# Reordering of the chunk schedules on the Tensor, Scalar and Vector engines, with the RMS-scaled rows moved into the GELU scratch buffer

A Trainium2 kernel in raw Bass, reviewed for correctness before it was run.

## The reference

~~~python
import numpy as np
import jax
import jax.numpy as jnp
def _softmax(x, axis=-1):
    return jax.nn.softmax(x, axis=axis)
def _gelu(x):
    return jax.nn.gelu(x, approximate=True)
def _silu(x):
    return jax.nn.silu(x)
def _sigmoid(x):
    return jax.nn.sigmoid(x)
def _layernorm(x, axis=-1, eps=1e-05):
    m = jnp.mean(x, axis=axis, keepdims=True)
    v = jnp.var(x, axis=axis, keepdims=True)
    return (x - m) / jnp.sqrt(v + eps)
def _scatter_add(tgt, idx, src, axis=0):
    return tgt.at[idx].add(src)
def _segment_sum(src, seg, n):
    return jax.ops.segment_sum(src, seg, n)
kernel_name = 'mk_seq_preln_d1_jaxref_r4_49629d'
def setup_inputs(seed: int=0):
    np.random.seed(seed)
    _w = jnp.asarray
    def _L0_attn_setup():
        import jax, jax.numpy as jnp
        import numpy as np
        B, S, D, H, DFF = (4, 512, 256, 16, 1024)
        HD = D // H
        def rmsnorm(x, scale, eps=1e-06):
            var = jnp.mean(jnp.square(x), axis=-1, keepdims=True)
            return x * jax.lax.rsqrt(var + eps) * scale
        def gdn_attention(x, wq, bq, wk, bk, wv, bv, wbeta, bbeta, wo, bo):
            b, s, _ = x.shape
            q = (x @ wq + bq).reshape(b, s, H, HD)
            k = (x @ wk + bk).reshape(b, s, H, HD)
            v = (x @ wv + bv).reshape(b, s, H, HD)
            k = k / (jnp.linalg.norm(k, axis=-1, keepdims=True) + 1e-06)
            beta = jax.nn.sigmoid(x @ wbeta + bbeta)[..., None]
            q = jnp.transpose(q, (1, 0, 2, 3))
            k = jnp.transpose(k, (1, 0, 2, 3))
            v = jnp.transpose(v, (1, 0, 2, 3))
            beta = jnp.transpose(beta, (1, 0, 2, 3))
            def _step(Sm, inputs):
                q_t, k_t, v_t, beta_t = inputs
                Sk = jnp.einsum('bhde,bhe->bhd', Sm, k_t)
                delta = v_t - Sk
                Sm = Sm + beta_t[..., None] * jnp.einsum('bhd,bhe->bhde', delta, k_t)
                o_t = jnp.einsum('bhde,bhe->bhd', Sm, q_t)
                return (Sm, o_t)
            S0 = jnp.zeros((b, H, HD, HD), x.dtype)
            _, outputs = jax.lax.scan(_step, S0, (q, k, v, beta))
            outputs = jnp.transpose(outputs, (1, 0, 2, 3)).reshape(b, s, D)
            return outputs @ wo + bo
        key = jax.random.key(seed)
        ks = jax.random.split(key, 16)
        s = 1.0 / np.sqrt(D)
        inp = {'x': jax.random.normal(ks[0], (B, S, D), jnp.float32), 'wq': jax.random.normal(ks[1], (D, D), jnp.float32) * s, 'bq': jnp.zeros((D,), jnp.float32), 'wk': jax.random.normal(ks[2], (D, D), jnp.float32) * s, 'bk': jnp.zeros((D,), jnp.float32), 'wv': jax.random.normal(ks[3], (D, D), jnp.float32) * s, 'bv': jnp.zeros((D,), jnp.float32), 'wbeta': jax.random.normal(ks[4], (D, H), jnp.float32) * s, 'bbeta': jnp.zeros((H,), jnp.float32), 'wo': jax.random.normal(ks[5], (D, D), jnp.float32) * s, 'bo': jnp.zeros((D,), jnp.float32), 'w1': jax.random.normal(ks[6], (D, DFF), jnp.float32) * s, 'b1': jnp.zeros((DFF,), jnp.float32), 'w2': jax.random.normal(ks[7], (DFF, D), jnp.float32) * (1.0 / np.sqrt(DFF)), 'b2': jnp.zeros((D,), jnp.float32), 'ln1_scale': jnp.ones((D,), jnp.float32), 'ln2_scale': jnp.ones((D,), jnp.float32)}
        return inp
    _L0_attn_in = _L0_attn_setup()
    def _L0_ffn_setup():
        import jax, jax.numpy as jnp
        import numpy as np
        R = 64
        key = jax.random.key(seed)
        k1, k2, k3 = jax.random.split(key, 3)
        B, S, D_IN, D_OUT = (8, 1024, 256, 256)
        x = jax.random.normal(k1, (B, S, D_IN), dtype=jnp.float32)
        weight = jax.random.normal(k2, (D_OUT, D_IN), dtype=jnp.float32) * (1.0 / np.sqrt(D_IN))
        disha = jax.random.normal(k3, (R, D_OUT), dtype=jnp.float32) * 0.01
        return {'x': x, 'weight': weight, 'disha': disha}
    _L0_ffn_in = _L0_ffn_setup()
    _d = {'L0_attn_x': _L0_attn_in['x'], 'L0_attn_wq': _L0_attn_in['wq'], 'L0_attn_bq': _L0_attn_in['bq'], 'L0_attn_wk': _L0_attn_in['wk'], 'L0_attn_bk': _L0_attn_in['bk'], 'L0_attn_wv': _L0_attn_in['wv'], 'L0_attn_bv': _L0_attn_in['bv'], 'L0_attn_wbeta': _L0_attn_in['wbeta'], 'L0_attn_bbeta': _L0_attn_in['bbeta'], 'L0_attn_wo': _L0_attn_in['wo'], 'L0_attn_bo': _L0_attn_in['bo'], 'L0_attn_w1': _L0_attn_in['w1'], 'L0_attn_b1': _L0_attn_in['b1'], 'L0_attn_w2': _L0_attn_in['w2'], 'L0_attn_b2': _L0_attn_in['b2'], 'L0_attn_ln1_scale': _L0_attn_in['ln1_scale'], 'L0_attn_ln2_scale': _L0_attn_in['ln2_scale'], 'L0_ffn_weight': _L0_ffn_in['weight'], 'L0_ffn_disha': _L0_ffn_in['disha']}
    _x0 = _d['L0_attn_x']
    _d['L0_attn_x'] = jax.random.normal(jax.random.fold_in(jax.random.key(seed), 1), (16, 512, 256), dtype=_x0.dtype)
    del _x0
    return _d
def reference(L0_attn_x, L0_attn_wq, L0_attn_bq, L0_attn_wk, L0_attn_bk, L0_attn_wv, L0_attn_bv, L0_attn_wbeta, L0_attn_bbeta, L0_attn_wo, L0_attn_bo, L0_attn_w1, L0_attn_b1, L0_attn_w2, L0_attn_b2, L0_attn_ln1_scale, L0_attn_ln2_scale, L0_ffn_weight, L0_ffn_disha):
    def _L0_attn_ref(x, wq, bq, wk, bk, wv, bv, wbeta, bbeta, wo, bo, w1, b1, w2, b2, ln1_scale, ln2_scale):
        import jax, jax.numpy as jnp
        import numpy as np
        B, S, D, H, DFF = (4, 512, 256, 16, 1024)
        HD = D // H
        def rmsnorm(x, scale, eps=1e-06):
            var = jnp.mean(jnp.square(x), axis=-1, keepdims=True)
            return x * jax.lax.rsqrt(var + eps) * scale
        def gdn_attention(x, wq, bq, wk, bk, wv, bv, wbeta, bbeta, wo, bo):
            b, s, _ = x.shape
            q = (x @ wq + bq).reshape(b, s, H, HD)
            k = (x @ wk + bk).reshape(b, s, H, HD)
            v = (x @ wv + bv).reshape(b, s, H, HD)
            k = k / (jnp.linalg.norm(k, axis=-1, keepdims=True) + 1e-06)
            beta = jax.nn.sigmoid(x @ wbeta + bbeta)[..., None]
            q = jnp.transpose(q, (1, 0, 2, 3))
            k = jnp.transpose(k, (1, 0, 2, 3))
            v = jnp.transpose(v, (1, 0, 2, 3))
            beta = jnp.transpose(beta, (1, 0, 2, 3))
            def _step(Sm, inputs):
                q_t, k_t, v_t, beta_t = inputs
                Sk = jnp.einsum('bhde,bhe->bhd', Sm, k_t)
                delta = v_t - Sk
                Sm = Sm + beta_t[..., None] * jnp.einsum('bhd,bhe->bhde', delta, k_t)
                o_t = jnp.einsum('bhde,bhe->bhd', Sm, q_t)
                return (Sm, o_t)
            S0 = jnp.zeros((b, H, HD, HD), x.dtype)
            _, outputs = jax.lax.scan(_step, S0, (q, k, v, beta))
            outputs = jnp.transpose(outputs, (1, 0, 2, 3)).reshape(b, s, D)
            return outputs @ wo + bo
        residual = x
        h = rmsnorm(x, ln1_scale)
        h = gdn_attention(h, wq, bq, wk, bk, wv, bv, wbeta, bbeta, wo, bo)
        x = h + residual
        residual = x
        h = rmsnorm(x, ln2_scale)
        h = jax.nn.gelu(h @ w1 + b1) @ w2 + b2
        return h + residual
    def _L0_ffn_ref(x, weight, disha):
        import jax, jax.numpy as jnp
        import numpy as np
        R = 64
        result = jnp.einsum('bsd,od->bso', x, weight)
        r = disha.shape[0]
        pooled = x.reshape(*x.shape[:-1], x.shape[-1] // r, r).sum(axis=-2)
        return result + pooled @ disha
    x = L0_attn_x
    x = x + _L0_attn_ref(_layernorm(x, axis=-1), L0_attn_wq, L0_attn_bq, L0_attn_wk, L0_attn_bk, L0_attn_wv, L0_attn_bv, L0_attn_wbeta, L0_attn_bbeta, L0_attn_wo, L0_attn_bo, L0_attn_w1, L0_attn_b1, L0_attn_w2, L0_attn_b2, L0_attn_ln1_scale, L0_attn_ln2_scale)
    x = x + _L0_ffn_ref(_layernorm(x, axis=-1), L0_ffn_weight, L0_ffn_disha)
    return x
_drawn_inputs = setup_inputs
def setup_inputs(seed=0):
    import zlib
    import numpy as np
    out = dict(_drawn_inputs(seed))
    spreads = {'L0_attn_bq': (0.0, 0.1),
     'L0_attn_bk': (0.0, 0.1),
     'L0_attn_bv': (0.0, 0.1),
     'L0_attn_bbeta': (0.0, 0.311),
     'L0_attn_bo': (0.0, 0.29),
     'L0_attn_b1': (0.0, 0.432),
     'L0_attn_b2': (0.0, 0.268),
     'L0_attn_ln1_scale': (1.0, 0.2),
     'L0_attn_ln2_scale': (1.0, 0.2)}
    factors = {}
    for name, (base, spread) in spreads.items():
        noise = np.random.default_rng([zlib.crc32(name.encode()), seed]).standard_normal(out[name].shape)
        drawn = base * np.exp(spread * noise) if base else spread * noise
        out[name] = jnp.asarray(drawn.astype(out[name].dtype))
    for name, factor in factors.items():
        out[name] = (out[name] * factor).astype(out[name].dtype)
    return out
~~~

## The kernel before

This version passed the check below.

Parts that the change does not touch are left out, as marked.

~~~python
from contextlib import ExitStack
import concourse.bass as bass
from concourse import mybir
F32 = mybir.dt.float32
F16 = mybir.dt.float16
ALU = mybir.AluOpType
ACT = mybir.ActivationFunctionType
P = 128
B, S, D, H, FF = 16, 512, 256, 16, 1024
E = D // H
C = 32
CHUNKS = S // C
G4 = 4
BG = B // G4
KT = D // P
MT = FF // P
Q4 = 4
HH = 2
UN = BG * KT * HH
LN = B * KT * HH
SEL = P // LN
Q2 = Q4 // SEL
RH = G4 // 2
HN = RH * P
EPS_LN, EPS_RMS, EPS_K = 1e-5, 1e-6, 1e-6
R64 = 64
assert LN * SEL == P and BG * C == P and Q4 * C == P
class Rota:
    def __init__(self, banks, filled, act_read, dve_read, phases, done):
        self.banks, self.sems = banks, (filled, act_read, dve_read)
        self.done = done
        self.at, self.per = {}, {}
        kinds = [list(phases.values())[-1][-1][1]] * len(banks)
        for ph, fills in phases.items():
            counts = [[0, 0, 0] for _ in banks]
            for i, (name, kind) in enumerate(fills):
                b = i % len(banks)
                self.at[name] = (ph, b, tuple(counts[b]), kinds[b], kind)
                counts[b][0] += 1
# ... lines 40 to 73 left out
def gated_delta_block(nc, A):
    x, out = A["L0_attn_x"], A["out"]
    ctx = ExitStack()
    with ctx:
        def sb(name, shape, dt=F32):
            return ctx.enter_context(nc.sbuf_tensor(name, shape, dt))
        def sem(name):
            return ctx.enter_context(nc.semaphore(name))
# ... lines 82 to 133 left out
        kj = sb("kj", [P, 2, BG * KT, C], F16)
        tblk = sb("tblk", [P, 2, UN, Q4, C], F16)
        bw = 2 * BG * KT * P
        def head_blocks(name):
            flat = sb(name, [P, HH * (bw + E)], F16)
            blocks = flat[:, 0:HH * bw].rearrange("p (h z u n) -> p h z u n", h=HH, z=2, n=P)
            diag = flat[:, :].rearrange("p (h w) -> p h w", h=HH)[:, :, 0:bw].rearrange("p h (v n) -> p h v n", n=P)
            return flat, blocks, diag
        kjb_flat, kjb, kjb_diag = head_blocks("kjb")
        ub_flat, ub, ub_diag = head_blocks("ub")
        of = sb("of", [P, 2, G4, KT, P], F16)
        xd = sb("xd", [P, 2, G4, D])
        rsd, nmr = sb("rsd", [P, 2, G4]), sb("nmr", [P, 2, G4])
        x1 = sb("x1", [P, G4, D])
        ssq, sdr, rdr = sb("ssq", [P, G4]), sb("sdr", [P, G4]), sb("rdr", [P, G4])
        hd = sb("hd", [P, 2, KT, B * C], F16)
        ge = sb("ge", [P, 2, 2, HN])
        gg = sb("gg", [P, 2, MT, HN], F16)
        mv2, sdy, rdy = sb("mv2", [P, G4, 2]), sb("sdy", [P, G4]), sb("rdy", [P, G4])
        bn6d = sb("bn6d", [P, G4, 6])
        ps = [ctx.enter_context(nc.psum_tensor(f"ps{i}", [P, 512], F32)) for i in range(8)]
        state, ubank, xbank = ps[0], ps[1], [ps[2], ps[3]]
        wa_loaded, wb_loaded = sem("wa_loaded"), sem("wb_loaded")
        setup_pool, setup_act = sem("setup_pool"), sem("setup_act")
        setup_dve, setup_pe = sem("setup_dve"), sem("setup_pe")
        x_loaded, stats_ready, sd1_ready = sem("x_loaded"), sem("stats_ready"), sem("sd1_ready")
        ms_ready, sd2_ready, hs_ready = sem("ms_ready"), sem("sd2_ready"), sem("hs_ready")
        rn_ready, knhi_ready = sem("rn_ready"), sem("knhi_ready")
        kn_split, kblk_ready, beta_ready = sem("kn_split"), sem("kblk_ready"), sem("beta_ready")
        phi_ready, p_ready = sem("phi_ready"), sem("p_ready")
# ... lines 164 to 203 left out
        def tokens(ap, c, b):
            return ap.rearrange("(r b) t d -> b t r d", b=BG)[b, bass.ds(c * C, C), :, :]
        def mm3(out_, lh, rh, first, last=True, skip=False):
            passes = ((0, 0), (0, 1), (1, 0))
            for n, (a, b) in enumerate(passes):
# ... lines 209 to 211 left out
        def turn64(out_, in_, hp):
            if hp.start == 0:
                return nc.tensor.transpose(out_[hp], in_, ident[hp, hp])
            return nc.tensor.matmul(out_[hp], in_, ident[hp, hp], start=True, stop=True)
        def sp_load_a(sp, c, first=False):
            if not first:
                sp.wait_ge(*ra.on_filled("hT1", c - 1))
# ... lines 219 to 230 left out
        def pe_turn(pe, a):
            for h in range(2):
                n = f"hT{h}"
                pe.wait_ge(hs_ready, a * G4 + (h + 1) * RH)
                pe.wait_ge(*ra.on_free(n, a))
                for r in range(RH):
# ... lines 237 to 330 left out
        def pe_u(pe, c, r):
# ... lines 332 to 342 left out
            ins.then_inc(u_filled, 1)
        def pe_s_and_o(pe, c, k, r):
            pe.wait_ge(ublk_ready, c * G4 + r + 1)
            pe.wait_ge(p_ready, c * G4 + r + 1)
# ... lines 347 to 354 left out
            for b in range(BG):
                for g in range(KT):
                    for hh in range(HH):
                        s = (b * KT + g) * 2 * C + C
                        ins = mm3(xbank[r % 2][:, s:s + C], lambda z: ub[:, hh, z, b * KT + g, :],
                                  lambda z: pt[:, z, k, g, r * BG + b, hh, :], False, True, True)
            ins.then_inc(o_filled, 1)
        def add_row(out_, which):
            nc.tensor.matmul(out_, ones_row[:, :], bias_rows[:, 0, which, :], start=True, stop=False)
            nc.tensor.matmul(out_, ones_row[:, :], bias_rows[:, 1, which, :], start=False, stop=False)
        def pe_out_proj(pe, d, h):
            n = f"x1{h}"
            pe.wait_ge(o_ready, d * G4 + (h + 1) * RH)
            pe.wait_ge(*rd.on_free(n, d))
            for r in range(RH):
                add_row(rd.bank(n)[:, r * D:(r + 1) * D], 0)
                for t in range(KT):
                    ins = mm3(rd.bank(n)[:, r * D:(r + 1) * D], lambda z: of[:, z, h * RH + r, t, :],
                              lambda z: wo[:, z, t, :], False, t == KT - 1)
            ins.then_inc(rd.filled(n), 1)
        def pe_turn_d(pe, d, tag, ready):
            for h in range(2):
                n = f"{tag}{h}"
                pe.wait_ge(ready, d * G4 + (h + 1) * RH)
                pe.wait_ge(*rd.on_free(n, d))
                for r in range(RH):
                    for t in range(KT):
                        s = (r * KT + t) * P
                        ins = nc.tensor.transpose(rd.bank(n)[:, s:s + P], x1[:, h * RH + r, t * P:(t + 1) * P],
                                                  ident[:, :])
                ins.then_inc(rd.filled(n), 1)
        def pe_w1(pe, d, h, fills):
            pe.wait_ge(*rd.on_dve(f"h1{h}", d))
            for m2 in fills:
                n = f"w1{h}{m2}"
                pe.wait_ge(*rd.on_free(n, d))
                for j in range(2):
                    m = m2 * 2 + j
                    for t in range(KT):
                        ins = mm3(rd.bank(n)[:, j * HN:(j + 1) * HN], lambda z: w1[:, z, t, m * P:(m + 1) * P],
                                  lambda z: hd[:, z, t, h * HN:(h + 1) * HN], t == 0, t == KT - 1)
                ins.then_inc(rd.filled(n), 1)
        def pe_w2(pe, d, h, r, half):
            n = f"w2{h}"
            if r == 0 and half == 0:
                pe.wait_ge(*rd.on_free(n, d))
                pe.wait_ge(gl_ready[h], d * 4 + 4)
# ... lines 402 to 408 left out
        def pe_ffn(pe, d):
            for h in range(2):
                n = f"ff{h}"
                pe.wait_ge(*rd.on_dve(f"h2{h}", d))
                pe.wait_ge(*rd.on_free(n, d))
                for r in range(RH):
                    s = (h * RH + r) * P
                    for t in range(KT):
                        ins = mm3(rd.bank(n)[:, r * D:(r + 1) * D], lambda z: hd[:, z, t, s:s + P],
                                  lambda z: wffn[:, z, t, :], t == 0, t == KT - 1)
                ins.then_inc(rd.filled(n), 1)
        def pe_chunk(pe, c, k, t=True, a=True, d=True, o=True):
            if a:
                pe_project(pe, c + 1, "k")
                pe_project(pe, c + 1, "q")
            if o:
                pe_turn_d(pe, c - 2, "h2", hs2_ready)
            if a:
                pe_norms(pe, c + 1)
                pe_project(pe, c + 1, "v")
                pe_norms_back(pe, c + 1)
            if o:
                pe_ffn(pe, c - 2)
            if a:
                pe_beta(pe, c + 1)
            if d:
                pe_out_proj(pe, c - 1, 0)
                pe_out_proj(pe, c - 1, 1)
            if a:
                pe_gram(pe, c + 1, 0)
            if d:
                pe_turn_d(pe, c - 1, "h1", hs1_ready)
            if a:
                pe_gram(pe, c + 1, 1)
            if d:
                pe_w1(pe, c - 1, 0, [0])
            if a:
                pe_gram(pe, c + 1, 2)
            if d:
                pe_w1(pe, c - 1, 0, [1])
            if a:
                pe_gram(pe, c + 1, 3)
            if d:
                pe_w1(pe, c - 1, 0, [2])
            pe_ksqs(pe, c, k, 0)
            if d:
                pe_w1(pe, c - 1, 0, [3])
            if a:
                pe_lanes(pe, c + 1, [0, 1])
# ... lines 458 to 462 left out
            if d:
                pe_w2(pe, c - 1, 0, 0, 0)
            pe_u(pe, c, 0)
            if d:
                pe_w2(pe, c - 1, 0, 0, 1)
            pe_s_and_o(pe, c, k, 0)
            pe_u(pe, c, 1)
            if d:
                pe_w2(pe, c - 1, 0, 1, 0)
            pe_ksqs(pe, c, k, 2)
            if d:
                pe_w2(pe, c - 1, 0, 1, 1)
            pe_s_and_o(pe, c, k, 1)
            pe_u(pe, c, 2)
            if d:
                pe_w1(pe, c - 1, 1, [0, 1])
            pe_ksqs(pe, c, k, 3)
            if d:
                pe_w1(pe, c - 1, 1, [2, 3])
            pe_s_and_o(pe, c, k, 2)
            pe_u(pe, c, 3)
            if d:
                pe_w2(pe, c - 1, 1, 0, 0)
                pe_w2(pe, c - 1, 1, 0, 1)
            pe_s_and_o(pe, c, k, 3)
            if t:
                pe_turn(pe, c + 2)
            if d:
                pe_w2(pe, c - 1, 1, 1, 0)
                pe_w2(pe, c - 1, 1, 1, 1)
        def row_halves(bank):
            return bank[:, :].rearrange("p (r t n) -> p t r n", r=RH, t=KT)
        def col_halves(tile, z, h):
            return tile[:, z, :, h * HN:(h + 1) * HN].rearrange("p t (r n) -> p t r n", r=RH)
        def act_norm1(act, a):
            act.wait_ge(stats_ready, a + 1)
            nc.scalar.activation(sd1[:, :], mv[:, :, 1], ACT.Sqrt, bias=eps_ln[:, 0:1]).then_inc(sd1_ready, 1)
# ... lines 500 to 542 left out
        def act_keys_high(act, a, k):
            for g in range(KT):
                act.wait_ge(*ra.on_dve(f"kr{g}", a))
                nc.scalar.activation(kq[:, 0, k, 0, g, :], kraw[:, g, :], ACT.Copy).then_inc(knhi_ready, 1)
        def act_gram(act, a, r):
            for g in range(KT):
                n = f"G{r}{g}"
# ... lines 550 to 552 left out
                nc.scalar.activation(dst[:, r * BG:(r + 1) * BG, g, :, :], src,
                                     ACT.Copy).then_inc(ra.act_read(n), 1)
        def act_p_high(act, a, k, r):
            act.wait_ge(*ra.on_dve(f"G{r}0", a))
            act.wait_ge(*ra.on_dve(f"G{r}1", a))
# ... lines 558 to 594 left out
        def act_o(act, c, r, d):
            act.wait_ge(o_filled, c * G4 + r + 1)
            if d:
                act.wait_ge(*rd.on_filled(f"x1{r // RH}", c - 1))
            src = xbank[r % 2][:, :].rearrange("p (b g s) -> p g b s", b=BG, g=KT)[:, :, :, C:2 * C]
            dst = of[:, 0, r, :, :].rearrange("p g (b t) -> p g b t", b=BG)
            nc.scalar.activation(dst, src, ACT.Copy).then_inc(oh_ready, 1)
        def act_layer_norm(act, d, k):
            act.wait_ge(xd_loaded, d * (16 * BG) + 16 * BG)
# ... lines 604 to 607 left out
        def act_squares(act, d):
            for r in range(G4):
                act.wait_ge(*rd.on_dve(f"x1{r // RH}", d))
                nc.scalar.activation(ge[:, r // 2, r % 2, :], x1[:, r, :], ACT.Square,
                                     accum_out=ssq[:, r:r + 1]).then_inc(ssq_ready, 1)
# ... lines 613 to 615 left out
        def act_turned_d(act, d, tag):
            for h in range(2):
                n = f"{tag}{h}"
                act.wait_ge(*rd.on_filled(n, d))
                nc.scalar.activation(col_halves(hd, 0, h), row_halves(rd.bank(n)),
                                     ACT.Copy).then_inc(rd.act_read(n), 1)
        def act_gelu(act, d, h, fills):
            for m2 in fills:
                n = f"w1{h}{m2}"
# ... lines 625 to 639 left out
        def act_chunk(act, c, k, t=True, a=True, d=True, o=True):
# ... lines 641 to 647 left out
            if o:
                act_turned_d(act, c - 2, "h2")
            if a:
                act_norms(act, c + 1)
                act_values(act, c + 1, 1 - k)
            if d:
                act_layer_norm(act, c - 1, 1 - k)
            if a:
                act_keys_high(act, c + 1, 1 - k)
                act_beta(act, c + 1)
            if d:
                act_squares(act, c - 1)
            if a:
                act_tanh(act, c + 1)
                act_gram(act, c + 1, 0)
            if d:
                act_turned_d(act, c - 1, "h1")
            if a:
                act_p_high(act, c + 1, 1 - k, 0)
                act_gram(act, c + 1, 1)
            if d:
                act_gelu(act, c - 1, 0, [0])
            if a:
                act_p_high(act, c + 1, 1 - k, 1)
                act_gram(act, c + 1, 2)
            if d:
                act_gelu(act, c - 1, 0, [1])
            if a:
                act_p_high(act, c + 1, 1 - k, 2)
                act_gram(act, c + 1, 3)
            if d:
                act_gelu(act, c - 1, 0, [2])
            if a:
                act_p_high(act, c + 1, 1 - k, 3)
            act_r(act, c, 0)
            if d:
                act_gelu(act, c - 1, 0, [3])
            if a:
                act_lanes(act, c + 1)
            act_r(act, c, 1)
            act_t(act, c)
            act_t_blocks(act, c, 0)
            act_u(act, c, 0)
            act_t_blocks(act, c, 1)
            act_o(act, c, 0, d)
            act_u(act, c, 1)
            act_t_blocks(act, c, 2)
            act_r(act, c, 2)
            act_o(act, c, 1, d)
            act_u(act, c, 2)
            if d:
                act_gelu(act, c - 1, 1, [0, 1])
            act_t_blocks(act, c, 3)
            act_r(act, c, 3)
            if d:
                act_gelu(act, c - 1, 1, [2, 3])
            if t:
                act_norm1(act, c + 2)
            act_o(act, c, 2, d)
            act_u(act, c, 3)
            if t:
                act_norm2(act, c + 2)
            act_o(act, c, 3, d)
            if t:
                act_turned(act, c + 2)
        V = nc.vector
        def dve_keep_norm(dve, n, k, d):
# ... lines 715 to 717 left out
            V.scalar_tensor_tensor(out=nmr[:, k, :], in0=mv[:, :, 0], scalar=-1.0, in1=rstd[:, :],
                                   op0=ALU.mult, op1=ALU.mult).then_inc(dve_step, own.one())
            dve.wait_ge(dve_step, own.n)
        def dve_norm1(dve, a):
# ... lines 722 to 728 left out
        def dve_norm2(dve, a):
            dve.wait_ge(sd1_ready, a + 1)
            V.reciprocal(rstd[:, :], sd1[:, :]).then_inc(dve_step, own.one())
            dve.wait_ge(dve_step, own.n)
            V.tensor_tensor(ms[:, :], mv[:, :, 1], rstd[:, :], ALU.mult).then_inc(dve_step, own.one())
            dve.wait_ge(dve_step, own.n)
            V.tensor_tensor(ms[:, :], ms[:, :], rstd[:, :], ALU.mult).then_inc(dve_step, own.one())
            dve.wait_ge(dve_step, own.n)
            V.tensor_scalar(ms[:, :], ms[:, :], EPS_RMS, None, ALU.add).then_inc(ms_ready, 1)
        def dve_norm3(dve, a):
            dve.wait_ge(sd2_ready, a + 1)
            V.reciprocal(rr[:, :], sd2[:, :]).then_inc(dve_step, own.one())
            dve.wait_ge(dve_step, own.n)
            V.tensor_tensor(rr[:, :], rr[:, :], rstd[:, :], ALU.mult).then_inc(dve_step, own.one())
            dve.wait_ge(dve_step, own.n)
            for r in range(G4):
                V.tensor_scalar(xa[:, r, :], xa[:, r, :], mv[:, r, 0:1], rr[:, r:r + 1],
                                ALU.subtract, ALU.mult).then_inc(hs_ready, 1)
        def dve_turned(dve, a):
            for h in range(2):
# ... lines 749 to 759 left out
        def dve_norms(dve, a):
            for g in range(KT):
                dve.wait_ge(*ra.on_act(f"ks{g}", a))
            V.tensor_scalar(sdk[:, :, :], sdk[:, :, :], EPS_K, None, ALU.add).then_inc(dve_step, own.one())
            dve.wait_ge(dve_step, own.n)
            V.reciprocal(rnk[:, :, :], sdk[:, :, :]).then_inc(dve_step, own.one())
# ... lines 766 to 769 left out
        def dve_beta(dve, a):
            dve.wait_ge(tanh_ready, a + 1)
            V.tensor_scalar(beta_f[:, :], beta_f[:, :], 0.5, 0.5, ALU.mult, ALU.add).then_inc(dve_step, own.one())
            dve.wait_ge(dve_step, own.n)
            V.transpose(beta_t[:, :, :].rearrange("p b t -> p (b t)"), beta_f[:, :]).then_inc(dve_step, own.one())
            dve.wait_ge(dve_step, own.n)
            V.tensor_copy(beta_j[:, :].rearrange("p (b g) -> p b g", g=KT * HH),
                          beta_t[:, :, 0:KT * HH]).then_inc(beta_ready, 1)
        def dve_keys(dve, a):
            for g in range(KT):
                n = f"kr{g}"
                dve.wait_ge(*ra.on_filled(n, a))
                V.tensor_tensor(kraw[:, g, :], kraw[:, g, :], ra.bank(n)[:, :], ALU.mult).then_inc(ra.dve_read(n), 1)
        def dve_keys_low(dve, a, k):
            dve.wait_ge(knhi_ready, a * KT + KT)
            V.tensor_tensor(kq[:, 1, k, 0, :, :], kraw[:, :, :], kq[:, 0, k, 0, :, :],
                            ALU.subtract).then_inc(kn_split, 1)
            dve.wait_ge(kn_split, a + 1)
        def dve_key_blocks(dve, a, k, r, first=False):
            if not (first and r < 2):
                dve.wait_ge(*ra.on_filled(f"G{(r - 2) % G4}1", a if r >= 2 else a - 1))
            for z in range(2):
                src = kq[:, z, k, :, :, r * P:(r + 1) * P].rearrange("p w g (b t) -> p w g b t", b=BG)
                for hh in range(HH):
                    V.tensor_scalar(kqm[:, r % 2, z, :, hh, :, :].rearrange("p (g b) w t -> p w g b t", g=KT), src,
                                    par_col[:, hh:hh + 1], None, ALU.mult)
            if not (first and r == 0):
                dve.wait_ge(*ra.on_filled(f"G{(r - 1) % G4}1", a if r else a - 1))
            src = kq[:, :, k, 0, :, r * P:(r + 1) * P].rearrange("p z g (b t) -> p z g b t", b=BG)
            for q in range(Q4):
                ins = V.tensor_scalar(kblk[:, :, :, q, :].rearrange("p z (g b) t -> p z g b t", g=KT), src,
                                      quad_col[:, q:q + 1], None, ALU.mult)
            ins.then_inc(kblk_ready, 1)
        def dve_p_mask(dve, a, r):
            dve.wait_ge(p_ready, a * G4 + r)
            for g in range(KT):
                n = f"G{r}{g}"
                dve.wait_ge(*ra.on_act(n, a))
                src = ra.bank(n)[:, :].rearrange("p (u s) -> p u s", s=2 * C)[:, :, C:2 * C]
                V.tensor_tensor(ptmp[:, g, :, :], src, causal[:, :].unsqueeze(1).to_broadcast([P, BG * HH, C]),
                                ALU.mult).then_inc(ra.dve_read(n), 1)
        def dve_p_low(dve, a, k, r):
            dve.wait_ge(phi_ready, a * G4 + r + 1)
            V.tensor_tensor(p_part(1, k, r), ptmp[:, :, :, :], p_part(0, k, r), ALU.subtract).then_inc(p_ready, 1)
        def dve_state(dve, c):
            dve.wait_ge(sh_ready, c + 1)
            V.tensor_tensor(st[:, 1, :], state[:, :], st[:, 0, :], ALU.subtract).then_inc(dve_step, own.one())
            dve.wait_ge(dve_step, own.n)
        def dve_s_blocks(dve, c, r):
            dve.wait_ge(ksqs_done, c * G4 + r)
            for z in range(2):
# ... lines 821 to 875 left out
        def dve_o(dve, c, r):
            dve.wait_ge(oh_ready, c * G4 + r + 1)
            src = xbank[r % 2][:, :].rearrange("p (b g s) -> p g b s", b=BG, g=KT)[:, :, :, C:2 * C]
            dst = of[:, :, r, :, :].rearrange("p z g (b t) -> p z g b t", b=BG)
            V.tensor_tensor(dst[:, 1], src, dst[:, 0], ALU.subtract).then_inc(o_ready, 1)
        def dve_x1(dve, d, h):
            dve.wait_ge(lnx_ready, d + 1)
            n = f"x1{h}"
            dve.wait_ge(*rd.on_filled(n, d))
            rs = slice(h * RH, (h + 1) * RH)
            V.tensor_tensor(x1[:, rs, :], rd.bank(n)[:, :].rearrange("p (r d) -> p r d", r=RH), x1[:, rs, :],
                            ALU.add).then_inc(rd.dve_read(n), 1)
        def dve_residual(dve, d, k):
            dve.wait_ge(*rd.on_dve("x10", d))
            dve.wait_ge(*rd.on_dve("x11", d))
            V.tensor_tensor(xd[:, k, :, :], xd[:, k, :, :], x1[:, :, :], ALU.add).then_inc(dve_step, own.one())
        def dve_rms(dve, d):
            dve.wait_ge(sdr_ready, d + 1)
            V.reciprocal(rdr[:, :], sdr[:, :]).then_inc(dve_step, own.one())
            dve.wait_ge(dve_step, own.n)
            for r in range(G4):
                V.tensor_scalar(x1[:, r, :], x1[:, r, :], rdr[:, r:r + 1], None, ALU.mult).then_inc(hs1_ready, 1)
        def dve_turned_d(dve, d, tag):
            for h in range(2):
                n = f"{tag}{h}"
                dve.wait_ge(*rd.on_act(n, d))
                V.tensor_tensor(col_halves(hd, 1, h), row_halves(rd.bank(n)), col_halves(hd, 0, h),
                                ALU.subtract).then_inc(rd.dve_read(n), 1)
        def dve_gelu(dve, d, fills):
            for m2 in fills:
                dve.wait_ge(*rd.on_act(f"w11{m2}", d))
                ms2 = slice(m2 * 2, m2 * 2 + 2)
                V.tensor_tensor(gg[:, 1, ms2, :], ge[:, m2 % 2, :, :], gg[:, 0, ms2, :],
                                ALU.subtract).then_inc(gl_ready[1], 1)
        def dve_y(dve, d, k, h):
            n = f"w2{h}"
            dve.wait_ge(*rd.on_filled(n, d))
            rs = slice(h * RH, (h + 1) * RH)
            V.tensor_tensor(xd[:, k, rs, :], rd.bank(n)[:, :].rearrange("p (r d) -> p r d", r=RH), xd[:, k, rs, :],
                            ALU.add).then_inc(rd.dve_read(n), 1)
            dve.wait_ge(*rd.on_dve(n, d))
# ... lines 917 to 923 left out
        def dve_y_norm(dve, d, k):
# ... lines 925 to 927 left out
            for r in range(G4):
                V.tensor_scalar(x1[:, r, :], xd[:, k, r, :], mv2[:, r, 0:1], rdy[:, r:r + 1],
                                ALU.subtract, ALU.mult).then_inc(hs2_ready, 1)
        def dve_out(dve, d, k):
            for h in range(2):
# ... lines 933 to 937 left out
        def dve_chunk(dve, c, k, t=True, a=True, d=True, o=True):
            n, l = c + 1, c - 1
            dve_state(dve, c)
            dve_s_blocks(dve, c, 0)
            if o:
                dve_y_norm(dve, c - 2, k)
            if a:
                dve_queries(dve, n, 1 - k)
            if o:
                dve_turned_d(dve, c - 2, "h2")
            if a:
                dve_norms(dve, n)
                dve_keys(dve, n)
            if o:
                dve_out(dve, c - 2, k)
            if a:
                dve_keys_low(dve, n, 1 - k)
                dve_key_blocks(dve, n, 1 - k, 0)
            if d:
                dve_x1(dve, l, 0)
            if d:
                dve_x1(dve, l, 1)
                dve_residual(dve, l, 1 - k)
                dve_rms(dve, l)
            if a:
                dve_key_blocks(dve, n, 1 - k, 1)
                dve_p_mask(dve, n, 0)
            if d:
                dve_turned_d(dve, l, "h1")
            if not d:
                dve_p_low(dve, n, 1 - k, 0)
            if a:
                dve_key_blocks(dve, n, 1 - k, 2)
                dve_p_mask(dve, n, 1)
            if not d:
                dve_p_low(dve, n, 1 - k, 1)
            if a:
                dve_key_blocks(dve, n, 1 - k, 3)
                dve_p_mask(dve, n, 2)
                dve_keep_norm(dve, n, 1 - k, d)
                dve_beta(dve, n)
            if not d:
                dve_p_low(dve, n, 1 - k, 2)
            if a:
                dve_p_mask(dve, n, 3)
            if not d:
                dve_p_low(dve, n, 1 - k, 3)
            dve_r(dve, c, k, 0)
            dve_r_low(dve, c, 0)
            dve_s_blocks(dve, c, 1)
            dve_kj(dve, c, k, 0)
            dve_r(dve, c, k, 1)
            dve_r_low(dve, c, 1)
            dve_t(dve, c)
            dve_t_blocks(dve, c, 0)
            dve_s_blocks(dve, c, 2)
            dve_u(dve, c, 0)
            dve_t_blocks(dve, c, 1)
            dve_kj(dve, c, k, 1)
            dve_o(dve, c, 0)
            dve_u(dve, c, 1)
            dve_t_blocks(dve, c, 2)
            dve_r(dve, c, k, 2)
            dve_r_low(dve, c, 2)
            dve_s_blocks(dve, c, 3)
            if d:
                dve_y(dve, l, 1 - k, 0)
            dve_kj(dve, c, k, 2)
            dve_o(dve, c, 1)
            dve_u(dve, c, 2)
            dve_t_blocks(dve, c, 3)
            if d:
                dve_gelu(dve, l, [0, 1])
            if t:
                dve_norm1(dve, c + 2)
            dve_r(dve, c, k, 3)
            dve_r_low(dve, c, 3)
            if d:
                dve_gelu(dve, l, [2, 3])
            if t:
                dve_norm2(dve, c + 2)
            dve_kj(dve, c, k, 3)
            dve_o(dve, c, 2)
            dve_u(dve, c, 3)
            if t:
# ... lines 1023 to 1033 left out
        def pool_gelu(pool, d, m2):
            pool.wait_ge(*rd.on_act(f"w10{m2}", d))
            ms2 = slice(m2 * 2, m2 * 2 + 2)
            nc.gpsimd.tensor_tensor(gg[:, 1, ms2, :], ge[:, m2 % 2, :, :], gg[:, 0, ms2, :],
                                    ALU.subtract).then_inc(gl_ready[0], 1)
        def pool_chunk(pool, c, k, a=True, d=True):
            for r in range(G4):
                if a and d:
# ... lines 1042 to 1044 left out
            if a:
                pool_inverse(pool, c + 1)
        def pool_inverse(pool, a, first=False):
            g = nc.gpsimd
            if not first:
# ... lines 1050 to 1055 left out
            g.tensor_tensor(al[:, :, :, :], al[:, :, :, :], beta_i.unsqueeze(3).to_broadcast([P, C, Q2, C]),
                            ALU.mult).then_inc(pool_step, pown.one())
            g.memset(tl[:, :, :, :].rearrange("p i q m -> p (i q m)"), 0.0).then_inc(pool_step, pown.one())
            pool.wait_ge(pool_step, pown.n)
# ... lines 1060 to 1065 left out
            for j in range(C - 1):
# ... lines 1067 to 1069 left out
                g.tensor_tensor(tmp, al[:, j + 1:C, :, j:j + 1].to_broadcast(shape),
                                tl[:, j:j + 1, :, 0:cols].to_broadcast(shape), ALU.mult).then_inc(pool_step, pown.one())
                pool.wait_ge(pool_step, pown.n)
                dst = tl[:, j + 1:C, :, 0:cols]
# ... lines 1074 to 1104 left out
        def _(sp):
            sp_load_a(sp, 0, True)
            for dst, src in loads_a:
                sp.dma_start(dst, src, allow_slow_non_contiguous=True).then_inc(wa_loaded, 16)
            sp.wait_ge(setup_pool, 1)
            for dst, src in late:
                sp.dma_start(dst, src).then_inc(wa_loaded, 16)
            for dst, src in loads_b:
                sp.dma_start(dst, src, allow_slow_non_contiguous=True).then_inc(wb_loaded, 16)
            sp_load_a(sp, 1)
            sp_load_d(sp, 0, 0)
# ... lines 1116 to 1128 left out
        def _(pool):
# ... lines 1130 to 1150 left out
            g.affine_select(out=quad_col[:, :], in_=quad_col[:, :], compare_op=ALU.is_ge, fill=0.0, base=0,
                                 pattern=[[-C, Q4]], channel_multiplier=1).then_inc(pool_step, pown.one())
            pool.wait_ge(pool_step, pown.n)
            g.affine_select(out=quad_col[:, :], in_=quad_col[:, :], compare_op=ALU.is_ge, fill=0.0,
                                 base=C - 1, pattern=[[C, Q4]], channel_multiplier=-1).then_inc(pool_step, pown.one())
            pool.wait_ge(pool_step, pown.n)
            for q in range(Q4):
# ... lines 1158 to 1240 left out
        def _(pe):
# ... lines 1242 to 1259 left out
                pe_gram(pe, 0, r)
            pe_lanes(pe, 0, range(4))
            pe_lanes_beta(pe, 0)
            pe_turn(pe, 1)
            pe_chunk(pe, 0, 0, d=False, o=False)
            pe_chunk(pe, 1, 1, o=False)
            with pe.Fori(1, CHUNKS // 2 - 1) as p:
                pe_chunk(pe, p * 2, 0)
                pe_chunk(pe, p * 2 + 1, 1)
            pe_chunk(pe, CHUNKS - 2, 0, t=False)
            pe_chunk(pe, CHUNKS - 1, 1, t=False, a=False)
            last = CHUNKS - 1
            pe_turn_d(pe, last - 1, "h2", hs2_ready)
            pe_ffn(pe, last - 1)
            pe_out_proj(pe, last, 0)
            pe_out_proj(pe, last, 1)
            pe_turn_d(pe, last, "h1", hs1_ready)
            for h in range(2):
                pe_w1(pe, last, h, range(4))
                for r in range(RH):
                    pe_w2(pe, last, h, r, 0)
                    pe_w2(pe, last, h, r, 1)
            pe_turn_d(pe, last, "h2", hs2_ready)
            pe_ffn(pe, last)
        @block.vector
        def _(dve):
            dve.wait_ge(setup_pool, 2)
            V.memset(wb_pad.rearrange("p t h -> p (t h)"), 0.0).then_inc(dve_step, own.one())
            dve_norm1(dve, 0)
            dve.wait_ge(wa_loaded, 16 * (len(loads_a) + len(late)))
            V.tensor_scalar(beta_bias[:, :], beta_bias[:, :], 0.5, None, ALU.mult)
            for t in range(KT):
                for w in range(3):
                    V.tensor_scalar(sq_in[:, w, t, :], sq_in[:, w, t, :], ln_cols[:, 0, t:t + 1], None, ALU.mult)
                src = wb_in[:, t, :].rearrange("p (g q h) -> p q g h", g=KT, q=Q4)
                dst = wb_pad[:, t, :].rearrange("p (q s) -> p q s", q=Q4)[:, :, 0:4].rearrange(
                    "p q (g h) -> p q g h", g=KT)
                ins = V.tensor_scalar(dst, src, ln_cols[:, 0, t:t + 1], None, ALU.mult)
            ins.then_inc(setup_dve, 1)
            dve_norm2(dve, 0)
# ... lines 1300 to 1308 left out
            for t in range(KT):
                V.tensor_scalar(w1_in[:, t, :], w1_in[:, t, :], ln_cols[:, 1, t:t + 1], None, ALU.mult)
            dve.wait_ge(setup_pe, 1)
            for t in range(KT):
                ins = V.tensor_tensor(sq_in[:, 5, t, :], ps[6][:, t * D:(t + 1) * D], dish, ALU.add)
            ins.then_inc(setup_dve, 1)
            dve_norms(dve, 0)
            dve_keys(dve, 0)
            dve_beta(dve, 0)
            dve.wait_ge(setup_act, 2)
            V.tensor_tensor(wo[:, 1, :, :], sq_in[:, 3], wo[:, 0, :, :], ALU.subtract)
            V.tensor_tensor(wffn[:, 1, :, :], sq_in[:, 5], wffn[:, 0, :, :], ALU.subtract)
            V.tensor_tensor(bias_rows[:, 1, :, :], bias_in[:, :, :], bias_rows[:, 0, :, :], ALU.subtract)
            V.tensor_tensor(w1[:, 1, :, :], w1_in, w1[:, 0, :, :], ALU.subtract)
            V.tensor_tensor(w2[:, 1, :, :], w2_in, w2[:, 0, :, :], ALU.subtract).then_inc(setup_dve, 1)
            dve_keys_low(dve, 0, 0)
            for r in range(G4):
                dve_key_blocks(dve, 0, 0, r, True)
                dve_p_mask(dve, 0, r)
            dve_norm1(dve, 1)
            dve_norm2(dve, 1)
            dve_norm3(dve, 1)
            dve_turned(dve, 1)
            dve_chunk(dve, 0, 0, d=False, o=False)
            dve_chunk(dve, 1, 1, o=False)
            dve.wait_ge(dve_step, own.n)
            dve.sem_clear(dve_step)
            own.n = 0
            with dve.Fori(1, CHUNKS // 2 - 1) as p:
                dve_chunk(dve, p * 2, 0)
# ... lines 1339 to 1341 left out
                own.n = 0
            dve_chunk(dve, CHUNKS - 2, 0, t=False)
            dve_chunk(dve, CHUNKS - 1, 1, t=False, a=False)
            last = CHUNKS - 1
# ... lines 1346 to 1360 left out
_INS = ['L0_attn_x', 'L0_attn_wq', 'L0_attn_bq', 'L0_attn_wk', 'L0_attn_bk', 'L0_attn_wv', 'L0_attn_bv',
        'L0_attn_wbeta', 'L0_attn_bbeta', 'L0_attn_wo', 'L0_attn_bo', 'L0_attn_w1', 'L0_attn_b1', 'L0_attn_w2',
        'L0_attn_b2', 'L0_attn_ln1_scale', 'L0_attn_ln2_scale', 'L0_ffn_weight', 'L0_ffn_disha']
def kernel(**inputs):
# ... lines 1365 to 1370 left out
    for name in _INS:
        a = _np.ascontiguousarray(inputs[name])
        arrays[f"in_{name}_dram"] = a
        args[name] = nc.dram_tensor(f"in_{name}_dram", a.shape, _mybir.dt.from_np(a.dtype), kind="ExternalInput").ap()
    args["out"] = nc.dram_tensor("out_0_dram", (16, 512, 256), _mybir.dt.float32, kind="ExternalOutput").ap()
# ... lines 1376 to 1379 left out
~~~

## The change

The change aims to shorten the critical path of each chunk. `dve_rms` writes its result to `hs1`, a view of `ge`, so that `x1` survives and the residual add can move later. `dve_key_blocks` is split so that the key halves are built before the causal mask of the previous Gram block. `act_p_high` follows directly after its own `act_gram`, and parts of the second FFN half, with their GELU work, move earlier between the state-update steps.

~~~diff
--- before.py
+++ after.py
@@ -23,9 +23,9 @@
 RH = G4 // 2
 HN = RH * P
 EPS_LN, EPS_RMS, EPS_K = 1e-5, 1e-6, 1e-6
 R64 = 64
-assert LN * SEL == P and BG * C == P and Q4 * C == P
+assert D == HN and LN * SEL == P and BG * C == P and Q4 * C == P
 class Rota:
     def __init__(self, banks, filled, act_read, dve_read, phases, done):
         self.banks, self.sems = banks, (filled, act_read, dve_read)
         self.done = done
@@ -147,8 +147,9 @@
         x1 = sb("x1", [P, G4, D])
         ssq, sdr, rdr = sb("ssq", [P, G4]), sb("sdr", [P, G4]), sb("rdr", [P, G4])
         hd = sb("hd", [P, 2, KT, B * C], F16)
         ge = sb("ge", [P, 2, 2, HN])
+        hs1 = ge[:, :, :, :].rearrange("p a j n -> p (a j) n")
         gg = sb("gg", [P, 2, MT, HN], F16)
         mv2, sdy, rdy = sb("mv2", [P, G4, 2]), sb("sdy", [P, G4]), sb("rdy", [P, G4])
         bn6d = sb("bn6d", [P, G4, 6])
         ps = [ctx.enter_context(nc.psum_tensor(f"ps{i}", [P, 512], F32)) for i in range(8)]
@@ -371,17 +372,17 @@
                 for t in range(KT):
                     ins = mm3(rd.bank(n)[:, r * D:(r + 1) * D], lambda z: of[:, z, h * RH + r, t, :],
                               lambda z: wo[:, z, t, :], False, t == KT - 1)
             ins.then_inc(rd.filled(n), 1)
-        def pe_turn_d(pe, d, tag, ready):
+        def pe_turn_d(pe, d, tag, src, ready):
             for h in range(2):
                 n = f"{tag}{h}"
                 pe.wait_ge(ready, d * G4 + (h + 1) * RH)
                 pe.wait_ge(*rd.on_free(n, d))
                 for r in range(RH):
                     for t in range(KT):
                         s = (r * KT + t) * P
-                        ins = nc.tensor.transpose(rd.bank(n)[:, s:s + P], x1[:, h * RH + r, t * P:(t + 1) * P],
+                        ins = nc.tensor.transpose(rd.bank(n)[:, s:s + P], src[:, h * RH + r, t * P:(t + 1) * P],
                                                   ident[:, :])
                 ins.then_inc(rd.filled(n), 1)
         def pe_w1(pe, d, h, fills):
             pe.wait_ge(*rd.on_dve(f"h1{h}", d))
@@ -421,9 +422,9 @@
             if a:
                 pe_project(pe, c + 1, "k")
                 pe_project(pe, c + 1, "q")
             if o:
-                pe_turn_d(pe, c - 2, "h2", hs2_ready)
+                pe_turn_d(pe, c - 2, "h2", x1, hs2_ready)
             if a:
                 pe_norms(pe, c + 1)
                 pe_project(pe, c + 1, "v")
                 pe_norms_back(pe, c + 1)
@@ -436,9 +437,9 @@
                 pe_out_proj(pe, c - 1, 1)
             if a:
                 pe_gram(pe, c + 1, 0)
             if d:
-                pe_turn_d(pe, c - 1, "h1", hs1_ready)
+                pe_turn_d(pe, c - 1, "h1", hs1, hs1_ready)
             if a:
                 pe_gram(pe, c + 1, 1)
             if d:
                 pe_w1(pe, c - 1, 0, [0])
@@ -471,21 +472,23 @@
                 pe_w2(pe, c - 1, 0, 1, 0)
             pe_ksqs(pe, c, k, 2)
             if d:
                 pe_w2(pe, c - 1, 0, 1, 1)
+                pe_w1(pe, c - 1, 1, [0])
             pe_s_and_o(pe, c, k, 1)
             pe_u(pe, c, 2)
             if d:
-                pe_w1(pe, c - 1, 1, [0, 1])
+                pe_w1(pe, c - 1, 1, [1])
             pe_ksqs(pe, c, k, 3)
             if d:
                 pe_w1(pe, c - 1, 1, [2, 3])
             pe_s_and_o(pe, c, k, 2)
             pe_u(pe, c, 3)
             if d:
                 pe_w2(pe, c - 1, 1, 0, 0)
+            pe_s_and_o(pe, c, k, 3)
+            if d:
                 pe_w2(pe, c - 1, 1, 0, 1)
-            pe_s_and_o(pe, c, k, 3)
             if t:
                 pe_turn(pe, c + 2)
             if d:
                 pe_w2(pe, c - 1, 1, 1, 0)
@@ -659,27 +662,28 @@
                 act_squares(act, c - 1)
             if a:
                 act_tanh(act, c + 1)
                 act_gram(act, c + 1, 0)
+            if a:
+                act_p_high(act, c + 1, 1 - k, 0)
             if d:
                 act_turned_d(act, c - 1, "h1")
             if a:
-                act_p_high(act, c + 1, 1 - k, 0)
                 act_gram(act, c + 1, 1)
+            if a:
+                act_p_high(act, c + 1, 1 - k, 1)
             if d:
                 act_gelu(act, c - 1, 0, [0])
-            if a:
-                act_p_high(act, c + 1, 1 - k, 1)
                 act_gram(act, c + 1, 2)
+            if a:
+                act_p_high(act, c + 1, 1 - k, 2)
             if d:
                 act_gelu(act, c - 1, 0, [1])
-            if a:
-                act_p_high(act, c + 1, 1 - k, 2)
                 act_gram(act, c + 1, 3)
+            if a:
+                act_p_high(act, c + 1, 1 - k, 3)
             if d:
                 act_gelu(act, c - 1, 0, [2])
-            if a:
-                act_p_high(act, c + 1, 1 - k, 3)
             act_r(act, c, 0)
             if d:
                 act_gelu(act, c - 1, 0, [3])
             if a:
@@ -692,12 +696,14 @@
             act_o(act, c, 0, d)
             act_u(act, c, 1)
             act_t_blocks(act, c, 2)
             act_r(act, c, 2)
+            if d:
+                act_gelu(act, c - 1, 1, [0])
             act_o(act, c, 1, d)
             act_u(act, c, 2)
             if d:
-                act_gelu(act, c - 1, 1, [0, 1])
+                act_gelu(act, c - 1, 1, [1])
             act_t_blocks(act, c, 3)
             act_r(act, c, 3)
             if d:
                 act_gelu(act, c - 1, 1, [2, 3])
@@ -784,16 +790,17 @@
             dve.wait_ge(knhi_ready, a * KT + KT)
             V.tensor_tensor(kq[:, 1, k, 0, :, :], kraw[:, :, :], kq[:, 0, k, 0, :, :],
                             ALU.subtract).then_inc(kn_split, 1)
             dve.wait_ge(kn_split, a + 1)
-        def dve_key_blocks(dve, a, k, r, first=False):
+        def dve_key_halves(dve, a, k, r, first=False):
             if not (first and r < 2):
                 dve.wait_ge(*ra.on_filled(f"G{(r - 2) % G4}1", a if r >= 2 else a - 1))
             for z in range(2):
                 src = kq[:, z, k, :, :, r * P:(r + 1) * P].rearrange("p w g (b t) -> p w g b t", b=BG)
                 for hh in range(HH):
                     V.tensor_scalar(kqm[:, r % 2, z, :, hh, :, :].rearrange("p (g b) w t -> p w g b t", g=KT), src,
                                     par_col[:, hh:hh + 1], None, ALU.mult)
+        def dve_key_blocks(dve, a, k, r, first=False):
             if not (first and r == 0):
                 dve.wait_ge(*ra.on_filled(f"G{(r - 1) % G4}1", a if r else a - 1))
             src = kq[:, :, k, 0, :, r * P:(r + 1) * P].rearrange("p z g (b t) -> p z g b t", b=BG)
             for q in range(Q4):
@@ -893,9 +900,9 @@
             dve.wait_ge(sdr_ready, d + 1)
             V.reciprocal(rdr[:, :], sdr[:, :]).then_inc(dve_step, own.one())
             dve.wait_ge(dve_step, own.n)
             for r in range(G4):
-                V.tensor_scalar(x1[:, r, :], x1[:, r, :], rdr[:, r:r + 1], None, ALU.mult).then_inc(hs1_ready, 1)
+                V.tensor_scalar(hs1[:, r, :], x1[:, r, :], rdr[:, r:r + 1], None, ALU.mult).then_inc(hs1_ready, 1)
         def dve_turned_d(dve, d, tag):
             for h in range(2):
                 n = f"{tag}{h}"
                 dve.wait_ge(*rd.on_act(n, d))
@@ -951,30 +958,33 @@
             if o:
                 dve_out(dve, c - 2, k)
             if a:
                 dve_keys_low(dve, n, 1 - k)
+                dve_key_halves(dve, n, 1 - k, 0)
                 dve_key_blocks(dve, n, 1 - k, 0)
             if d:
                 dve_x1(dve, l, 0)
-            if d:
                 dve_x1(dve, l, 1)
-                dve_residual(dve, l, 1 - k)
+            if a:
+                dve_key_halves(dve, n, 1 - k, 1)
+                dve_p_mask(dve, n, 0)
+                dve_key_blocks(dve, n, 1 - k, 1)
+            if d:
                 dve_rms(dve, l)
-            if a:
-                dve_key_blocks(dve, n, 1 - k, 1)
-                dve_p_mask(dve, n, 0)
+            if not d:
+                dve_p_low(dve, n, 1 - k, 0)
+            if a:
+                dve_key_halves(dve, n, 1 - k, 2)
+                dve_p_mask(dve, n, 1)
+                dve_key_blocks(dve, n, 1 - k, 2)
             if d:
                 dve_turned_d(dve, l, "h1")
             if not d:
-                dve_p_low(dve, n, 1 - k, 0)
-            if a:
-                dve_key_blocks(dve, n, 1 - k, 2)
-                dve_p_mask(dve, n, 1)
-            if not d:
                 dve_p_low(dve, n, 1 - k, 1)
             if a:
+                dve_key_halves(dve, n, 1 - k, 3)
+                dve_p_mask(dve, n, 2)
                 dve_key_blocks(dve, n, 1 - k, 3)
-                dve_p_mask(dve, n, 2)
                 dve_keep_norm(dve, n, 1 - k, d)
                 dve_beta(dve, n)
             if not d:
                 dve_p_low(dve, n, 1 - k, 2)
@@ -982,12 +992,14 @@
                 dve_p_mask(dve, n, 3)
             if not d:
                 dve_p_low(dve, n, 1 - k, 3)
             dve_r(dve, c, k, 0)
+            dve_s_blocks(dve, c, 1)
             dve_r_low(dve, c, 0)
-            dve_s_blocks(dve, c, 1)
             dve_kj(dve, c, k, 0)
             dve_r(dve, c, k, 1)
+            if d:
+                dve_residual(dve, l, 1 - k)
             dve_r_low(dve, c, 1)
             dve_t(dve, c)
             dve_t_blocks(dve, c, 0)
             dve_s_blocks(dve, c, 2)
@@ -1002,13 +1014,15 @@
             dve_s_blocks(dve, c, 3)
             if d:
                 dve_y(dve, l, 1 - k, 0)
             dve_kj(dve, c, k, 2)
+            if d:
+                dve_gelu(dve, l, [0])
             dve_o(dve, c, 1)
             dve_u(dve, c, 2)
             dve_t_blocks(dve, c, 3)
             if d:
-                dve_gelu(dve, l, [0, 1])
+                dve_gelu(dve, l, [1])
             if t:
                 dve_norm1(dve, c + 2)
             dve_r(dve, c, k, 3)
             dve_r_low(dve, c, 3)
@@ -1268,19 +1282,19 @@
                 pe_chunk(pe, p * 2 + 1, 1)
             pe_chunk(pe, CHUNKS - 2, 0, t=False)
             pe_chunk(pe, CHUNKS - 1, 1, t=False, a=False)
             last = CHUNKS - 1
-            pe_turn_d(pe, last - 1, "h2", hs2_ready)
+            pe_turn_d(pe, last - 1, "h2", x1, hs2_ready)
             pe_ffn(pe, last - 1)
             pe_out_proj(pe, last, 0)
             pe_out_proj(pe, last, 1)
-            pe_turn_d(pe, last, "h1", hs1_ready)
+            pe_turn_d(pe, last, "h1", hs1, hs1_ready)
             for h in range(2):
                 pe_w1(pe, last, h, range(4))
                 for r in range(RH):
                     pe_w2(pe, last, h, r, 0)
                     pe_w2(pe, last, h, r, 1)
-            pe_turn_d(pe, last, "h2", hs2_ready)
+            pe_turn_d(pe, last, "h2", x1, hs2_ready)
             pe_ffn(pe, last)
         @block.vector
         def _(dve):
             dve.wait_ge(setup_pool, 2)
@@ -1322,8 +1336,9 @@
             V.tensor_tensor(w1[:, 1, :, :], w1_in, w1[:, 0, :, :], ALU.subtract)
             V.tensor_tensor(w2[:, 1, :, :], w2_in, w2[:, 0, :, :], ALU.subtract).then_inc(setup_dve, 1)
             dve_keys_low(dve, 0, 0)
             for r in range(G4):
+                dve_key_halves(dve, 0, 0, r, True)
                 dve_key_blocks(dve, 0, 0, r, True)
                 dve_p_mask(dve, 0, r)
             dve_norm1(dve, 1)
             dve_norm2(dve, 1)
~~~

## The check

The check is the build for the chip, then a run in the instruction-level simulator with its race detector on. The run must end, and the outputs must be finite and agree with the reference within bounds. The ways it can end:

A. it passes
B. a data race: two accesses to the same memory (SBUF, PSUM or DRAM) that nothing orders, a PSUM bank conflict among them
C. a semaphore race: a wait that different increments can meet, or an increment or clear that is not ordered with a wait and can change what the wait sees
D. deadlock or hang: instructions wait on each other for ever, whether the build finds the cycle, the simulator stops, or the run times out
E. NaN or inf turns up in an output or on the way
F. wrong values: finite, but they differ from the reference by more than the check allows
G. a read of memory that was never written or still holds another tile's data, or an access out of bounds
H. the build refuses the kernel: no space, an operand or instruction that the hardware rules do not allow, or a check of the builder such as low-precision accumulation
I. the chip stops the program with an error

## The review, before the run

**`hs1` aliasing `ge`.** `assert D == HN` makes the view `[P, 4, 256]` exact.
- `act_squares` writes the same rows first. `dve_rms` waits `sdr_ready`, which follows those squares, so the write is ordered.
- PE reads both halves in `pe_turn_d(..., hs1, hs1_ready)` before it issues `w100`. `act_gelu(…, 0, [0])` overwrites `ge` only after `w100` is filled. Safe.
- All six `pe_turn_d` calls pass the right source.

**`x1` and `xd`.** `dve_residual` now runs after `dve_r(…, 1)`. `x1` is next written by `dve_y_norm`, later on the same engine and behind DVE's own waits on `dve_step`, which `dve_residual` increments. `dve_y` waits for `w20`, and that PE work depends on DVE blocks issued after the residual. Its `rd.on_dve("x10")` waits are merely older thresholds. Safe.

**`kqm`, `kblk`, `ptmp`.** `kblk_ready` is still raised once per r, after both parts. `kqm[r % 2]` still waits for Gram r-2 and `kblk` for Gram r-1. When `d` is False, DVE's `p_low(r)` precedes `p_mask(r+1)`, so `p_ready` reaches `a*4+r+1` in time. Safe.

**Rotation order.** PE still fills `w20, w110, w111, w112, w113, w21` in that order. ACT still reads the GELU banks in order. `w110` before `pe_s_and_o(1)` needs only earlier reads, so with all flags set the middle of the chunk has no cycle.

**ACT order with all flags set.** `p_high(r)` waits for `p_mask(r)`, which waits for ACT's `gram(r)` and for `p_low(r-1)`. All of these come earlier. Safe.

**The flags in `act_chunk`: the least trusted place.** The old text had `if a:` above `act_p_high(…, 1)` and `act_gram(…, 2)` together. The diff deletes that `if a:` along with the `act_p_high` line, and `act_gram` stays at its indentation. The result reads:

```
if d:
    act_gelu(act, c - 1, 0, [0])
    act_gram(act, c + 1, 2)
if a:
    act_p_high(act, c + 1, 1 - k, 2)
```

The same happens to `act_gram(act, c + 1, 3)` under `act_gelu(…, 0, [1])`. Gram reads 2 and 3 now depend on `d` instead of `a`. Inside `Fori` both flags are true and nothing shows.

The prologue chunk is called with `d=False, o=False` on PE and DVE, and ACT's matching call must carry the same flags. There c = 0 and n = 1.
- ACT issues `gram(1,0)`, `p_high(0)`, `gram(1,1)`, `p_high(1)`, then `p_high(2)` with no `gram(1,2)` before it.
- `p_high(2)` waits `ra.on_dve("G20", 1)`, the read made by DVE's `p_mask(1,2)`.
- DVE `p_mask(1,2)` passes `p_ready >= 6`: four from block 0, then `p_low(0)` and `p_low(1)`. It then waits `ra.on_act("G20", 1)`. Only the skipped `act_gram` raises that count, and no later ACT instruction can run.
- PE fills G20 and G21, then stops at `gram(1,3)`. That needs `kblk_ready` = 8, but `dve_key_blocks(3)` now comes after `p_mask(2)`, so the count stays at 7.

ACT waits for DVE, DVE waits for ACT, and PE waits for DVE. Each engine runs its own stream and meets the others only at semaphores (the Trainium skill, "Trainium Architecture — The Big Picture"), so nothing breaks the cycle.

The mirror case is the last chunk, with `a=False` and `d` true. ACT would issue `gram(16,2)` and wait for a fill PE never makes. The run stops well before that.

Nothing in the Python refuses the construction. The instructions executed before the stop show no new race, and no wrong value reaches an output first.

Chances: A 2%, B 2%, C 1%, D 92%, E 0.5%, F 1%, G 0.5%, H 0.5%, I 0.5%.

Forecast: D

## The result

The version deadlocked.

~~~text
DeadlockException: Deadlock detected!
simulate(): machine quiescent with 13 timeline(s) still parked — deadlock:
  core 0 I-102: parked on SemWait { wait: SyncWait { sync_type: semaphore, id: 152, ant_name: Some("a_filled1"), wait_mode: sem_ge_imm, wait_value: Some(27), wait_reg: None }, receive_overhead_ns: 0 }
  core 0 I-11720: parked on SemWait { wait: SyncWait { sync_type: semaphore, id: 154, ant_name: Some("a_act_read1"), wait_mode: sem_ge_imm, wait_value: Some(20), wait_reg: None }, receive_overhead_ns: 7 }
  core 0 I-11722: parked on DeviceAcquire { device: Engine { engine: DVE, component: WAIT_STAGE }, role: OTHER, parts: DeviceParts { mask: 65535, mode: 0 } }
  core 0 I-11724: parked on DeviceAcquire { device: Engine { engine: DVE, component: WAIT_STAGE }, role: OTHER, parts: DeviceParts { mask: 65535, mode: 0 } }
  core 0 I-11725: parked on DeviceAcquire { device: Engine { engine: DVE, component: WAIT_STAGE }, role: OTHER, parts: DeviceParts { mask: 65535, mode: 0 } }
  core 0 I-11726: parked on DeviceAcquire { device: Engine { engine: DVE, component: WAIT_STAGE }, role: OTHER, parts: DeviceParts { mask: 65535, mode: 0 } }
  core 0 I-11727: parked on DeviceAcquire { device: Engine { engine: DVE, component: WAIT_STAGE }, role: OTHER, parts: DeviceParts { mask: 65535, mode: 0 } }
  core 0 I-11728: parked on DeviceAcquire { device: Engine { engine: DVE, component: WAIT_STAGE }, role: OTHER, parts: DeviceParts { mask: 65535, mode: 0 } }
  core 0 I-11729: parked on DeviceAcquire { device: Engine { engine: DVE, component: WAIT_STAGE }, role: OTHER, parts: DeviceParts { mask: 65535, mode: 0 } }
  core 0 I-11731: parked on DeviceAcquire { device: Engine { engine: DVE, component: WAIT_STAGE }, role: OTHER, parts: DeviceParts { mask: 65535, mode: 0 } }
  core 0 I-1541: parked on SemWait { wait: SyncWait { sync_type: semaphore, id: 156, ant_name: Some("a_dve_read1"), wait_mode: sem_ge_imm, wait_value: Some(13), wait_reg: None }, receive_overhead_ns: 4 }
  core 0 I-3445: parked on SemWait { wait: SyncWait { sync_type: semaphore, id: 115, ant_name: Some("kblk_ready"), wait_mode: sem_ge_imm, wait_value: Some(8), wait_reg: None }, receive_overhead_ns: 12 }
  core 0 I-538: parked on SemWait { wait: SyncWait { sync_type: semaphore, id: 157, ant_name: Some("d_filled0"), wait_mode: sem_ge_imm, wait_value: Some(2), wait_reg: None }, receive_overhead_ns: 8 }
  Core 0: DVE waits for ACT, ACT waits for DVE.
  The program has branches, so an instruction said to be still to come may never run.
[cut]
~~~

## The repair

A later version passed the same check. Against the failing version:

~~~diff
--- before.py
+++ after.py
@@ -667,25 +667,25 @@
                 act_p_high(act, c + 1, 1 - k, 0)
             if d:
                 act_turned_d(act, c - 1, "h1")
             if a:
                 act_gram(act, c + 1, 1)
             if a:
                 act_p_high(act, c + 1, 1 - k, 1)
             if d:
                 act_gelu(act, c - 1, 0, [0])
+            if a:
                 act_gram(act, c + 1, 2)
-            if a:
                 act_p_high(act, c + 1, 1 - k, 2)
             if d:
                 act_gelu(act, c - 1, 0, [1])
+            if a:
                 act_gram(act, c + 1, 3)
-            if a:
                 act_p_high(act, c + 1, 1 - k, 3)
             if d:
                 act_gelu(act, c - 1, 0, [2])
             act_r(act, c, 0)
             if d:
                 act_gelu(act, c - 1, 0, [3])
             if a:
                 act_lanes(act, c + 1)
             act_r(act, c, 1)
~~~

## Which parts matter

Each of these was run through the same check:

- only the part of the repair at lines 676 to 677 (from `act_gram(act, c + 1, 2)`) of the failing version: deadlocked, as before
- only the part of the repair at lines 681 to 682 (from `act_gram(act, c + 1, 3)`) of the failing version: deadlocked, as before

## Why

**The fault.** In the failing version of `act_chunk` two Gram copies sit under the wrong guard:

```
            if d:
                act_gelu(act, c - 1, 0, [0])
                act_gram(act, c + 1, 2)
            if a:
                act_p_high(act, c + 1, 1 - k, 2)
```

`act_gram(act, c + 1, 3)` stands the same way under `if d:` after `act_gelu(act, c - 1, 0, [1])`. In the old text both calls were under `if a:`. The change removed that `if a:` line when it moved `act_p_high` up.

The chunk functions use Python flags, so a skipped call emits no instruction. Where `a` and `d` are both true, nothing differs. Chunk 0 has `d=False` and `a` true on PE and DVE. The calls of `act_chunk` are left out, but they must match for the pipeline to work.

**Order of events in chunk 0, block a = 1.**
- ACT's code order is gram 0, `p_high` 0, gram 1, `p_high` 1, `p_high` 2, `p_high` 3. Grams 2 and 3 are missing.
- DVE's code order after `dve_p_low` 1 goes on with `dve_key_halves` 3, `dve_p_mask` 2, `dve_key_blocks` 3.
- ACT's `p_high` 2 waits for `ra.on_dve("G20", 1)`, which `dve_p_mask` 2 raises.
- Before that, and after its wait on `p_ready`, `dve_p_mask` 2 waits for `ra.on_act("G20", 1)`, a count that the skipped gram 2 should have completed. No such ACT instruction exists in this chunk, and ACT cannot get past `p_high` 2.

The tool says the same: "DVE waits for ACT, ACT waits for DVE." The two waits, `a_act_read1` at 20 and `a_dve_read1` at 13, are on one bank index, as two readers of one fill would be.

PE is a follower. `kblk_ready` at 8 is 1·4 + 3 + 1, the key blocks for r = 3. They come after the stuck `dve_p_mask` 2, so the count stays at 7. The DVE entries parked on `WAIT_STAGE` are queued on that engine.

**The repair.** It puts `if a:` back above `act_gram(…, 2)` and above `act_gram(…, 3)`, and drops the `if a:` lines below them, which are no longer needed. Each copy again runs exactly when its fill, mask and `p_high` run. This restores the missing producers, so it is a cure.

Both parts are needed, as the runs show. With only lines 676 to 677, gram 3 is still missing. By the same reasoning `p_high` 3 and `dve_p_mask` 3 then wait on each other. With only lines 681 to 682, gram 2 is still missing. Each run deadlocked.

The `hs1` view, the split of `dve_key_blocks`, the later `dve_residual`, and the new PE and DVE orders all stay in the version that passed. They are not the cause.

**Not settled.** The bodies of `act_gram` and most of `Rota` are left out, so the values 20 and 13 cannot be recomputed. Nor can the waits on `a_filled1` and `d_filled0` be tied to certain lines. The mirror fault in the last chunk, where `a=False` would let ACT issue grams for block 16, was never reached. Its effect alone is not run.

## On a chip

The chip would hang as well: the increment that DVE waits for is not in the ACT instruction stream ahead of the wait on DVE at which ACT is held. This rests on the code and on the Trainium skill's "Debugging Trainium Hangs", which names an unsatisfiable set of semaphore waits as a cause of kernel hangs; no chip run is shown.

## The review in hindsight

The review was right, and its forecast D came with the right cycle. The deciding step was to apply the diff by hand and read the resulting indentation: "Gram reads 2 and 3 now depend on `d` instead of `a`." It then chose a call where `a` and `d` differ (`d=False` in the prologue) and traced ACT, DVE and PE through it.

Its predicted stop matches the tool. DVE and ACT hold each other, and a wait for `kblk_ready` = 8 is parked; the tool does not print the count of 7, which follows from the code order.

The main inferred link was that ACT's prologue call carries the same flags as those of PE and DVE. Those lines are left out, and the run bears the inference out. One slip shows: the change has five `pe_turn_d` calls, not six, which does not touch the forecast.

## What to carry to other kernels

When calls move between guarded groups in a schedule, write out the guard of every call after the edit, including neighbours that did not move. A deleted `if` line can silently hand the next call to the guard above it. Then trace the prologue and epilogue calls, where the flags differ, and check that each wait still has its producer emitted under the same flag on the other engine. In this kernel the steady-state loop has all flags set and cannot show this fault.
